# A change to a kernel

A Trainium2 kernel in raw Bass. Each change is traced through the code before it is run; then its result is given, and at the end why.

## The inputs

From the reference program:

~~~python
kernel_name = 'mk_xattn_ffn_d1_seqx_r4_1186a9'
~~~

The reference program's inputs, by name, type and shape:

~~~text
x: float32 [8, 256, 256]
ctx_1024: float32 [8, 77, 256]
mask_BxSxS2_ik1: int32 [8, 256, 77]
L0_xattn_gamma: float32 [256]
L0_xattn_beta: float32 [256]
L0_ffn_w_gate: float32 [256, 8]
L0_ffn_w_gate_up: float32 [8, 256, 2048]
L0_ffn_w_down: float32 [8, 1024, 256]
~~~

## The kernel

This version passes the check below. Parts that the changes do not touch are left out, as marked.

~~~python
from contextlib import ExitStack
import concourse.bass as bass
from concourse import mybir
F32 = mybir.dt.float32
F32R = mybir.dt.float32r
BF16 = mybir.dt.bfloat16
F16 = mybir.dt.float16
I32 = mybir.dt.int32
ALU = mybir.AluOpType
ACT = mybir.ActivationFunctionType
X = mybir.AxisListType.X
P = 128
OFF = -1e36
LOWEST = -3e38
TINY = 1.2e-38
EPS = 1e-5
def block_count(tokens, experts):
    return (2 * tokens - experts) // P + experts
def build(nc, x, ctx, mask, gamma, beta, w_gate, w_gate_up, w_down, out):
    B, S, D = x.shape
    T = ctx.shape[1]
    E, _, F2 = w_gate_up.shape
    F = F2 // 2
    KD = D // P
    TOK = B * S
    NT = TOK // P
    TPB = S // P
    NBLK = block_count(TOK, E)
    HALF = F // 2
    CH = HALF // P
    TE = T + E
    PIECE = 4 * D
    PIECES = (KD * F2 + F // P * D) // PIECE
    GU = KD * F2 // PIECE
    RAW = 3
    ROW = D + E
    BY_ACT = NT - 1
    MASKED = -2.0 ** 119
    ROUND = 1.5 * 2.0 ** 30
    QUOTA = 2
    PAIRS = B // 2
    FULL = TOK // P
    REGION = FULL * P
    VAL = D + 1 + E
    EPS_COL = 16.0 * EPS ** 0.5
    COLS = NBLK + FULL + 1
    GROUPS = [range(0, 4), range(4, 8), range(8, NT - 2), range(NT - 2, NT)]
# ... lines 48 to 53 left out
    rows_d = nc.dram_tensor("rows_d", (TOK + 1 + P, ROW), F32).ap()
    rows_t = rows_d[1:TOK + 1, :].rearrange("(b p j) d -> p b (j d)", b=B, j=TPB)
    with ExitStack() as stack:
        def sb(name, shape, dt=F32):
            return stack.enter_context(nc.sbuf_tensor(name, shape, dt))
        def sem(name):
            return stack.enter_context(nc.semaphore(name))
        ident = sb("ident", [P, P])
        before = sb("before", [P, P], BF16)
# ... lines 63 to 164 left out
        def place_sel(t):
            return (place_early if t < NT // 2 else place_late)[:, 2 * t % NT:2 * t % NT + 2, :]
        ban = sb("ban", [P, NT, T], BF16)
        bank = [stack.enter_context(nc.psum_tensor(f"bank{i}", [P, 512], F32)) for i in range(8)]
# ... lines 169 to 184 left out
        def over_e(ap, n):
            return ap.unsqueeze(2).to_broadcast([P, n, E])
        def over_t(ap, n):
            return ap.unsqueeze(1).to_broadcast([P, n, E])
        def tiles(b):
            return slice(TPB * b, TPB * (b + 1))
        def span(g):
            return slice(g[0], g[-1] + 1)
# ... lines 193 to 295 left out
        def arrival(b, s):
            return 8 * (b - s) + 16
        def later(b, n):
            return not isinstance(b, int) or b >= n
        def split_high(eng, c):
            eng.wait_ge(raw_in, 16 * (c + 1))
            eng.activation(w2[:, bass.ds(c % (2 * PIECES), 1), :, 0, :].rearrange("p a g d -> p (a g) d"),
                           raw[:, bass.ds(c % RAW, 1)].rearrange("p a g d -> p (a g) d"), ACT.Copy).then_inc(w_hi, 1)
        def split_low(eng, c):
            eng.wait_ge(w_hi, c + 1)
            piece = w2[:, bass.ds(c % (2 * PIECES), 1)]
            eng.tensor_tensor(piece[:, :, :, 1, :].rearrange("p a g d -> p (a g) d"),
                              raw[:, bass.ds(c % RAW, 1)].rearrange("p a g d -> p (a g) d"),
                              piece[:, :, :, 0, :].rearrange("p a g d -> p (a g) d").bitcast(F32),
                              ALU.subtract).then_inc(w_lo, 1)
        def pieces_due(eng, b):
            lo = eng.value_load(split_t[0:1, bass.ds(b, 1)], min_val=PIECES, max_val=PIECES * E)
            hi = eng.value_load(split_t[0:1, bass.ds(b + 1, 1)], min_val=PIECES, max_val=PIECES * E)
            return lo, hi
        def split_due(eng, pieces, split):
            lo, hi = pieces
            with eng.If(lo < hi):
                with eng.Fori(lo, hi) as c:
                    split(eng, c)
# ... lines 320 to 322 left out
            def load_x(b):
                sp.dma_start(x_sb[:, tiles(b), 0:D], x_t[:, b]).then_inc(x_in[b], 16)
# ... lines 325 to 358 left out
            sp.dma_start(out[TOK:TOK + P, :], empty[:, 0:D]).then_inc(spare_out, 16)
            for b in range(B):
                if b < B - 1:
                    sp.wait_ge(x1_set, b + 1)
                else:
                    sp.wait_ge(x1_last, 1)
                if b == B - 1:
                    sp.wait_ge(z_last, TPB)
                sp.dma_start(rows_t[:, b, :], x_sb[:, tiles(b), :].rearrange("p j d -> p (j d)")).then_inc(rows_out, 16)
                sp.dma_start(out_t[:, b], x_sb[:, tiles(b), 0:D]).then_inc(x1_out, 16)
                if 4 <= b < 4 + PIECES - RAW:
                    load_piece(0, RAW + b - 4)
            with sp.Fori(1, E) as e:
                for i in range(PIECES):
                    load_piece(e, i)
        @block.gpsimd
        def _(pool):
            pool.memset(ident[:], 0.0).then_inc(zeroed, 1)
            pool.memset(before[:], 0.0).then_inc(zeroed, 1)
            pool.memset(ident_b[:], 0.0).then_inc(zeroed, 1)
            pool.memset(up_to[:], 1.0).then_inc(zeroed, 1)
            pool.memset(least[:], 0.0).then_inc(zeroed, 1)
            pool.memset(ones[:], 1.0).then_inc(const, 1)
            pool.memset(ones_f[:], 1.0).then_inc(const, 1)
            pool.memset(neg_half[:], -0.5).then_inc(const, 1)
            pool.wait_ge(zeroed, 5)
            pool.affine_select(out=ident[:], in_=ident[:], compare_op=ALU.not_equal, fill=1.0, base=0,
                               pattern=[[-1, P]], channel_multiplier=1).then_inc(const, 1)
            def x_rstd(i):
                pool.wait_ge(var1, i + 1)
                pool.tensor_tensor(rstd[:, 4 * i:4 * (i + 1)], var_eps[:, 4 * i:4 * (i + 1)], neg_half[:, 0:4],
                                   ALU.pow).then_inc(rstd1, 1)
            def scales(b):
                pool.wait_ge(squared, TPB * (b + 1))
                pool.tensor_tensor(att_scale[:, tiles(b)], att_var[:, tiles(b)], neg_half[:, 0:TPB], ALU.pow).then_inc(att_scale_set, 1)
            def x1(b):
                pool.wait_ge(scaled_set, TPB * (b + 1))
                pool.wait_ge(x_gate_set, b + 1)
                pool.tensor_tensor(x_sb[:, tiles(b), :], scaled[:, b % 2], x_sb[:, tiles(b), :], ALU.add).then_inc(x1_set, 1)
            pool.affine_select(out=ident_b[:], in_=ident_b[:], compare_op=ALU.not_equal, fill=1.0, base=0,
                               pattern=[[-1, P]], channel_multiplier=1).then_inc(const, 1)
            pool.affine_select(out=before[:], in_=before[:], compare_op=ALU.is_ge, fill=1.0, base=0,
                               pattern=[[-1, P]], channel_multiplier=1).then_inc(const, 1)
            pool.memset(vals[:, :, 0:1], EPS_COL).then_inc(eps_col_set, 1)
            pool.affine_select(out=up_to[:], in_=up_to[:], compare_op=ALU.is_ge, fill=0.0, base=0,
                               pattern=[[1, E], [-1, E]], channel_multiplier=0).then_inc(const, 1)
            pool.affine_select(out=least[:], in_=least[:], compare_op=ALU.is_ge, fill=TINY, base=-1,
                               pattern=[[1, E], [-1, E]], channel_multiplier=0).then_inc(const, 1)
            pool.iota(neg_count[:], pattern=[[-1, P]], base=0, channel_multiplier=0,
                      allow_small_or_imprecise_dtypes=True).then_inc(const, 1)
            pool.iota(count_hi[:], pattern=[[P, P]], base=int(ROUND), channel_multiplier=0,
                      allow_small_or_imprecise_dtypes=True).then_inc(const, 1)
            pool.memset(begin[:], 0.0).then_inc(begin_set, 1)
            pool.wait_ge(begin_set, 1)
            pool.iota(begin[:, 0:NT * E].rearrange("p (n e) -> p n e", e=E), pattern=[[0, NT], [REGION // P, E]], base=0,
                      channel_multiplier=0, allow_small_or_imprecise_dtypes=True).then_inc(begin_set, 1)
            pool.iota(number[:].rearrange("p (b j) -> p b j", j=TPB), pattern=[[S, B], [1, TPB]], base=1, channel_multiplier=TPB,
                      allow_small_or_imprecise_dtypes=True).then_inc(const, 1)
            pool.iota(neg_number[:].rearrange("p (b j) -> p b j", j=TPB), pattern=[[-S, B], [-1, TPB]], base=-1,
                      channel_multiplier=-TPB, allow_small_or_imprecise_dtypes=True).then_inc(const, 1)
            pool.memset(gamma_b[:, D:ROW], 1.0).then_inc(const, 1)
            pool.iota(spare_no[:], pattern=[[0, 1]], base=TOK + 1, channel_multiplier=1,
                      allow_small_or_imprecise_dtypes=True).then_inc(const, 1)
            pool.iota(warm_i[:], pattern=[[0, 1]], base=0, channel_multiplier=1).then_inc(warm_i_set, 1)
            pool.iota(block_start[:], pattern=[[P, NBLK]], base=0, channel_multiplier=0,
                      allow_small_or_imprecise_dtypes=True).then_inc(const, 1)
            pool.memset(packed[:], 0.0).then_inc(packed_zero, 1)
            pool.memset(empty[:], 0.0).then_inc(empty_set, 1)
            pool.wait_ge(const, 15)
            pool.wait_ge(centred_set, 1)
            pool.tensor_copy(ctxT[:, :, :, T:TE], wg_sb[:, :, 0, :].unsqueeze(1).to_broadcast([P, B, KD, E])).then_inc(ctxw_set, 1)
            x_rstd(0)
            x_rstd(1)
            scales(0)
            x_rstd(2)
            x1(0)
            scales(1)
            x_rstd(3)
            for b in range(2, B):
                x1(b - 1)
                scales(b)
            def gather(b, at):
                if b >= 2:
                    pool.wait_ge(tokT_ps, b - 1)
                    pool.wait_ge(lead_set, b - 1)
                pool.indirect_dma_start(
                    out=tok[:, b % 2, :], out_offset=None,
                    in_=rows_d, in_offset=bass.IndirectOffsetOnAxis(ap=at, axis=0)).then_inc(tok_in[b % 2], 16)
            def add_beta(b):
                pool.wait_ge(beta_in, 16)
                pool.wait_ge(tok_in[b % 2], arrival(b, b % 2))
                pool.tensor_tensor(tok[:, b % 2, 0:D], tok[:, b % 2, 0:D], beta_b[:], ALU.add).then_inc(tok_beta, 1)
            def row_scale(b):
                pool.wait_ge(row_var_set, b + 1)
                s = b % 2
                pool.tensor_tensor(row_rstd[:, s:s + 1], row_var[:, s:s + 1], neg_half[:, 0:1], ALU.pow).then_inc(row_rstd_set, 1)
            def add(b):
                pool.wait_ge(y_set, b + 1)
                if b > 0:
                    pool.wait_ge(added, 16 * b)
                pool.indirect_dma_start(
                    out=out, out_offset=bass.IndirectOffsetOnAxis(ap=out_i[:, b:b + 1], axis=0),
                    in_=y_sb[:, b % 2, :], in_offset=None, compute_op=ALU.add).then_inc(added, 16)
            pool.wait_ge(rows_spare, 32)
            pool.wait_ge(warm_i_set, 1)
            pool.indirect_dma_start(
                out=warm_row[:], out_offset=None,
                in_=w_gate, in_offset=bass.IndirectOffsetOnAxis(ap=warm_i[:, 0:1], axis=0)).then_inc(warm_in, 16)
            pool.wait_ge(rows_out, 16 * B)
            pool.wait_ge(gather_0_set, 1)
            gather(0, gather_0[:, 0:1])
            row_scale(0)
            pool.wait_ge(gather_set, 1)
            gather(1, gather_i[:, 1:2])
            pool.wait_ge(tok_beta, 1)
            add_beta(1)
            row_scale(1)
            gather(2, gather_i[:, 2:3])
            add_beta(2)
            row_scale(2)
            pool.wait_ge(warm_in, 16)
            pool.wait_ge(out_set, 1)
            pool.wait_ge(x1_out, 16 * B)
            pool.wait_ge(spare_out, 16)
            for b in range(1, NBLK):
                if b + 2 < NBLK:
                    gather(b + 2, gather_i[:, b + 2:b + 3])
                    add_beta(b + 2)
                add(b - 1)
                if b + 2 < NBLK:
                    row_scale(b + 2)
            add(NBLK - 1)
            pool.wait_ge(added, 16 * NBLK)
        @block.vector
        def _(dve):
            done = {route: 0, tables: 0, index: 0}
            def after(chain):
                dve.wait_ge(chain, done[chain])
            def step(chain, ins):
                ins.then_inc(chain, 1)
                done[chain] += 1
            def ctx_means(i, b0, b1):
                dve.wait_ge(ctx_in[min(i, 1)], 16)
                dve.tensor_reduce(ctx_sum[:, b0:b1], vals[:, b0:b1, 1:D + 1], X, ALU.add).then_inc(ctx_sum_set, 1)
                dve.wait_ge(ctx_sum_set, i + 1)
                dve.tensor_scalar(ctx_mean[:, b0:b1], ctx_sum[:, b0:b1], -1.0 / D, None, ALU.mult).then_inc(ctx_mean_set, 1)
            def bans(i, b0, b1):
                dve.wait_ge(mask_in[i], 16)
                part = slice(TPB * b0, TPB * b1)
                dve.tensor_scalar(ban[:, part, :], cap[:, part, :].bitcast(I32), 0.0, MASKED, ALU.is_equal, ALU.mult).then_inc(ban_set, 1)
            def x_stats(i):
                four = slice(4 * i, 4 * (i + 1))
                for t in range(4 * i, 4 * (i + 1)):
                    if t % TPB == 0:
                        dve.wait_ge(x_in[t // TPB], 16)
                    dve.bn_stats(stats[:, t, :], x_sb[:, t, 0:D]).then_inc(stats1, 1)
                for t in range(4 * i, 4 * (i + 1)):
                    dve.wait_ge(stats1, t + 1)
                    dve.bn_aggr(mv[:, t, :], stats[:, t, :]).then_inc(mv1, 1)
                dve.wait_ge(mv1, 4 * (i + 1))
                dve.tensor_scalar(var_eps[:, four], mv[:, four, 1], EPS, None, ALU.add).then_inc(var1, 1)
            def masked_logits(b):
                dve.wait_ge(logit_ps, b + 1)
                dve.tensor_reduce(most[:, tiles(b)], ps_logit[b % 2][:, :, 0:T], X, ALU.max).then_inc(most_set, 1)
                dve.wait_ge(bias_set, 1)
                dve.tensor_tensor(x_gate[:, tiles(b), :], ps_logit[b % 2][:, :, T:TE], over_t(bias_g[:], TPB),
                                  ALU.add).then_inc(x_gate_set, 1)
                dve.wait_ge(most_set, b + 1)
                dve.wait_ge(rstd1, b // 2 + 1)
                dve.scalar_tensor_tensor(out=neg_max[:, tiles(b)], in0=most[:, tiles(b)], scalar=-1.0, in1=rstd[:, tiles(b)],
                                         op0=ALU.mult, op1=ALU.mult).then_inc(masked, 1)
            def last_gates():
                b = B - 1
                dve.wait_ge(att_scale_set, b + 1)
                dve.wait_ge(att_ps, TPB * (b + 1))
                dve.wait_ge(x_gate_set, b + 1)
                for t in range(TPB * b, TPB * (b + 1)):
                    dve.scalar_tensor_tensor(out=z[:, t, :], in0=ps_att[t % 3][:, D + 1:VAL], scalar=att_scale[:, t:t + 1],
                                             in1=x_gate[:, t, :], op0=ALU.mult, op1=ALU.add).then_inc(z_last, 1)
            def scaled_values(b, j):
                t = TPB * b + j
                dve.wait_ge(gamma_in, 16)
                dve.wait_ge(att_scale_set, b + 1)
                dve.wait_ge(att_ps, t + 1)
                if b >= 2:
                    dve.wait_ge(x1_set, b - 1)
                dve.scalar_tensor_tensor(out=scaled[:, b % 2, j, :], in0=ps_att[t % 3][:, 1:VAL], scalar=att_scale[:, t:t + 1],
                                         in1=gamma_b[:], op0=ALU.mult, op1=ALU.mult).then_inc(scaled_set, 1)
            def choose(g):
                n, part = len(g), span(g)
                zs = z[:, part, :]
                if g[-1] < NT - TPB:
                    dve.wait_ge(x1_set, g[-1] // TPB + 1)
                else:
                    dve.wait_ge(z_last, TPB)
                step(route, dve.tensor_tensor(versus[:, 0:n], zs.unsqueeze(2).to_broadcast([P, n, E, E]),
                                              zs.unsqueeze(3).to_broadcast([P, n, E, E]), ALU.subtract))
                after(route)
                step(route, dve.tensor_tensor(beaten[:, 0:n], versus[:, 0:n], least[:].unsqueeze(1).to_broadcast([P, n, E, E]),
                                              ALU.is_ge))
                after(route)
                step(route, dve.tensor_reduce(losses[:, part, :], beaten[:, 0:n], X, ALU.add))
                after(route)
                dve.tensor_scalar(chosen[:, part, :], losses[:, part, :], 1.5, None, ALU.is_lt).then_inc(chosen_set, 1)
            def slots(i, g):
                n, part = len(g), span(g)
                dve.wait_ge(chosen_set, i + 1)
                dve.wait_ge(rank_ps, i + 1)
                dve.tensor_tensor(slot_c[:, part, :], ps_rank[:, part, :], chosen[:, part, :], ALU.mult).then_inc(rank_read, 1)
                dve.wait_ge(rank_read, i + 1)
                step(route, dve.tensor_reduce(slot[:, part, 1], slot_c[:, part, :], X, ALU.max))
                step(route, dve.tensor_reduce(both[:, part], slot_c[:, part, :], X, ALU.add))
                after(route)
                step(route, dve.tensor_tensor(slot[:, part, 0], both[:, part], slot[:, part, 1], ALU.subtract))
                after(route)
                step(route, dve.tensor_scalar(hi[:, part, :], slot[:, part, :], 0.5 - P / 2, ROUND, ALU.add, ALU.add))
                after(route)
                dve.scalar_tensor_tensor(out=neg_lo[:, part, :], in0=hi[:, part, :], scalar=-ROUND, in1=slot[:, part, :],
                                         op0=ALU.add, op1=ALU.subtract).then_inc(parts_set, 1)
            def select(g):
                n, part = len(g), span(g)
                after(route)
                dve.tensor_tensor(token_sel[:, 2 * g[0]:2 * (g[-1] + 1), :].rearrange("p (n c) q -> p n c q", c=2),
                                  count_hi[:].unsqueeze(1).unsqueeze(1).to_broadcast([P, n, 2, P]),
                                  hi[:, part, :].unsqueeze(3).to_broadcast([P, n, 2, P]), ALU.is_equal).then_inc(token_set, 1)
            def last_places():
                dve.wait_ge(parts_set, len(GROUPS))
                for t in range(BY_ACT, NT):
                    for c in range(2):
                        dve.tensor_scalar(place_sel(t)[:, c, :], neg_count[:], neg_lo[:, t, c:c + 1], number[:, t:t + 1], ALU.is_equal, ALU.mult
                                          ).then_inc(last_place, 1)
            def row_stats(b, s, e):
                own = tok[:, s, bass.ds(D + e, 1)]
                if isinstance(b, int) and b == 0:
                    dve.wait_ge(tok_in[0], 16)
                    dve.wait_ge(beta_in, 16)
                    dve.tensor_tensor(tok[:, 0, 0:D], tok[:, 0, 0:D], beta_b[:], ALU.add).then_inc(tok_beta, 1)
                dve.wait_ge(tok_beta, b + 1)
                dve.bn_stats(row_stat[:, s, :], tok[:, s, 0:D]).then_inc(row_stats_set, 1)
                dve.max(top[:, s, :], tok[:, s, D:ROW]).then_inc(top_set, 1)
                dve.wait_ge(row_stats_set, b + 1)
                if not isinstance(b, int):
                    dve.sem_inc(row_seen, 1)
                dve.bn_aggr(row_mv[:, s, :], row_stat[:, s, :]).then_inc(row_mv_set, 1)
                dve.wait_ge(top_set, b + 1)
                dve.tensor_scalar(other[:, s:s + 1], own, top[:, s, 0:1], top[:, s, 1:2], ALU.subtract, ALU.subtract).then_inc(other_set, 1)
                dve.wait_ge(row_mv_set, b + 1)
                dve.tensor_scalar(tok[:, s, 0:D], tok[:, s, 0:D], row_mv[:, s, 0:1], None, ALU.subtract).then_inc(tok_set, 1)
                if later(b, 2):
                    dve.wait_ge(row_rstd_set, b - 1)
                dve.tensor_scalar(row_var[:, s:s + 1], row_mv[:, s, 1:2], EPS, None, ALU.add).then_inc(row_var_set, 1)
                dve.wait_ge(other_set, b + 1)
                dve.tensor_scalar(lead[:, s:s + 1], own, other[:, s:s + 1], 0.5, ALU.add, ALU.mult).then_inc(lead_set, 1)
            ends_row = ends[0:1, 0:E - 1].unsqueeze(1).to_broadcast([1, NBLK, E - 1])
            def block_experts():
                after(tables)
                start_row = block_start[:].unsqueeze(2).to_broadcast([1, NBLK, E - 1])
                step(tables, dve.tensor_tensor(past[:], start_row, ends_row, ALU.is_ge))
                after(tables)
                step(tables, dve.tensor_reduce(expert_f[:], past[:], X, ALU.add))
                after(tables)
                step(tables, dve.tensor_copy(expert_t[:], expert_f[:]))
            ctx_means(0, 0, 2)
            dve.wait_ge(colsum_ps, 1)
            dve.scalar_tensor_tensor(out=wg_sb[:, :, 0, :], in0=ps_colsum.unsqueeze(1).to_broadcast([P, KD, E]), scalar=-1.0 / D,
                                     in1=w_gate_sb[:], op0=ALU.mult, op1=ALU.add).then_inc(centred_set, 1)
            dve.wait_ge(centred_set, 1)
            dve.wait_ge(cols_in, 32 * KD)
            dve.scalar_tensor_tensor(out=wg_sb[:, :, 1, :], in0=wg_sb[:, :, 0, :], scalar=16.0,
                                     in1=gamma_c[:].unsqueeze(2).to_broadcast([P, KD, E]), op0=ALU.mult, op1=ALU.mult).then_inc(wg_set, 1)
            dve.tensor_tensor(wg_sb[:, :, 2, :], wg_sb[:, :, 0, :], beta_c[:].unsqueeze(2).to_broadcast([P, KD, E]),
                              ALU.mult).then_inc(wg_set, 1)
            ctx_means(1, 2, 4)
            bans(0, 0, 2)
            x_stats(0)
            dve.wait_ge(bias_ps, 1)
            dve.tensor_copy(bias_g[:], ps_bias).then_inc(bias_set, 1)
            masked_logits(0)
            ctx_means(2, 4, B)
            bans(1, 2, B)
            for i in range(B + 1):
                if i >= 2:
                    scaled_values(i - 2, 0)
                    scaled_values(i - 2, 1)
                if i + 1 < B:
                    masked_logits(i + 1)
                if i < 3:
                    x_stats(i + 1)
                if 3 <= i < 6:
                    split_low(dve, i - 3)
                if i == 5:
                    choose(GROUPS[0])
                if i == 6:
                    choose(GROUPS[1])
                if i == 7:
                    slots(0, GROUPS[0])
                    select(GROUPS[0])
            slots(1, GROUPS[1])
            select(GROUPS[1])
            choose(GROUPS[2])
            last_gates()
            scaled_values(B - 1, 0)
            scaled_values(B - 1, 1)
            slots(2, GROUPS[2])
            choose(GROUPS[3])
            dve.wait_ge(scaled_set, NT)
            dve.tensor_tensor(x_sb[:, tiles(B - 1), 0:D], scaled[:, (B - 1) % 2, :, 0:D], x_sb[:, tiles(B - 1), 0:D], ALU.add).then_inc(x1_last, 1)
            select(GROUPS[2])
            slots(3, GROUPS[3])
            select(GROUPS[3])
            last_places()
            step(tables, dve.tensor_scalar(count_up[:], ps_count, float(P - 1), None, ALU.add))
            after(tables)
            step(tables, dve.tensor_scalar(blocks_i[:], count_up[:], P.bit_length() - 1, None, ALU.arith_shift_right))
            dve.wait_ge(token_ps, len(GROUPS))
            step(index, dve.tensor_scalar(spare_0[:], ps_token[:, 0:1], 0.0, spare_no[:], ALU.is_equal, ALU.mult))
            after(index)
            dve.tensor_tensor(gather_0[:], ps_token[:, 0:1], spare_0[:], ALU.add).then_inc(gather_0_set, 1)
            after(tables)
            step(tables, dve.tensor_scalar(padded[:], blocks_i[:], float(P), float(P), ALU.mult, ALU.max))
            after(tables)
            step(tables, dve.tensor_tensor(cum_part[:], up_to[:], padded[:].unsqueeze(1).to_broadcast([P, E, E]), ALU.mult))
            after(tables)
            step(tables, dve.tensor_reduce(ends[:], cum_part[:], X, ALU.add))
            after(tables)
            step(tables, dve.tensor_tensor(start_f[:], ends[:], padded[:], ALU.subtract))
            after(tables)
            dve.tensor_scalar(start_i[:], start_f[:], 1.0 / P, None, ALU.mult).then_inc(start_set, 1)
            block_experts()
            split_low(dve, 3)
            row_stats(0, 0, 0)
            def tok_low(b, s):
                dve.wait_ge(tokT_hi_set, b + 1)
                dve.tensor_tensor(tokT_lo[:, s], ps_tokT.rearrange("p (k c) -> p k c", k=KD), tokT_hi[:, s].bitcast(F32),
                                  ALU.subtract).then_inc(tokT_lo_set, 1)
            def gate_half(b, s, h):
                dve.wait_ge(gated_set, 2 * b + h + 1)
                if later(b, 1):
                    dve.wait_ge(aT_ps, 2 * b + h - 1)
                dve.scalar_tensor_tensor(out=act[:, h, :], in0=ps_u[h][:, :], scalar=row_rstd[:, s:s + 1], in1=gated[:, h, :],
                                         op0=ALU.mult, op1=ALU.mult).then_inc(act_set, 1)
            def act_low(b, h):
                dve.wait_ge(aT_hi_set, 2 * b + h + 1)
                dve.tensor_tensor(aT_lo[:, h], ps_aT[h][:, :].rearrange("p (k c) -> p k c", k=CH), aT_hi[:, h].bitcast(F32),
                                  ALU.subtract).then_inc(aT_lo_set, 1)
            def weighted(b, s):
                dve.wait_ge(share_beta_set, b + 1)
                dve.wait_ge(down_done, 2 * b + 2)
                if later(b, 1):
                    dve.wait_ge(y_set, b)
                dve.scalar_tensor_tensor(out=y_low[:], in0=ps_y[:, D:2 * D], scalar=share_at[:, s:s + 1], in1=share_beta[:, s, :],
                                         op0=ALU.mult, op1=ALU.add).then_inc(y_low_set, 1)
                if later(b, 2):
                    dve.wait_ge(added, 16 * (b - 1))
                dve.wait_ge(y_low_set, b + 1)
                dve.scalar_tensor_tensor(out=y_sb[:, s, :], in0=ps_y[:, 0:D], scalar=share_at[:, s:s + 1],
                                         in1=y_low[:], op0=ALU.mult, op1=ALU.add).then_inc(y_set, 1)
            def expert_of(b):
                return dve.value_load(expert_t[0:1, bass.ds(b, 1)], min_val=0, max_val=E - 1)
            def experts(b, s, last=False, ahead=True):
                gate_half(b, s, 0)
                act_low(b - 1, 1)
                if not last:
                    tok_low(b + 1, 1 - s)
                    pieces = pieces_due(dve, b)
                gate_half(b, s, 1)
# ... lines 725 to 756 left out
            step(tables, dve.tensor_tensor(due[:, 0, :], due[:, 0, :], due[:, 1, :], ALU.add))
            after(tables)
            step(tables, dve.tensor_tensor(due[:, 0, 0:NBLK - 1], due[:, 0, 0:NBLK - 1], due[:, 3, 1:NBLK], ALU.max))
            after(tables)
            step(tables, dve.tensor_tensor(split_t[:, 1:NBLK + 1], due[:, 0, :], due[:, 2, :], ALU.min))
            after(tables)
            dve.memset(split_t[:, 0:1], PIECES).then_inc(tables_set, 1)
            gate_half(0, 0, 0)
            row_stats(1, 1, expert_of(1))
            tok_low(1, 1)
            gate_half(0, 0, 1)
            act_low(0, 0)
            split_low(dve, PIECES - 1)
            row_stats(2, 0, expert_of(2))
            split_due(dve, pieces_due(dve, 0), split_low)
            experts(1, 1)
            experts(2, 0)
            with dve.Fori(1, NBLK // 2 - 1) as i:
                experts(2 * i + 1, 1)
                experts(2 * i + 2, 0)
            experts(NBLK - 2, 1, ahead=False)
            experts(NBLK - 1, 0, last=True, ahead=False)
            act_low(NBLK - 1, 1)
            weighted(NBLK - 1, 0)
        @block.scalar
        def _(act_e):
            act_e.dma_start(vals[:, 0:2, 1:D + 1], ctx_t[:, 0:2, :]).then_inc(ctx_in[0], 16)
            act_e.dma_start(vals[:, 2:B, 1:D + 1], ctx_t[:, 2:B, :]).then_inc(ctx_in[1], 16)
            act_e.dma_start(cap[:, 0:4, :].rearrange("p (b j) t -> p b (j t)", j=TPB).bitcast(I32), mask_t[:, 0:2, :]).then_inc(mask_in[0], 16)
            def centre(b):
                act_e.wait_ge(ctx_mean_set, min(b // 2, 2) + 1)
                act_e.activation(vals[:, b, 1:D + 1], vals[:, b, 1:D + 1], ACT.Identity, bias=ctx_mean[:, b:b + 1]).then_inc(vals_set, 1)
            def copy_ctxT(g):
                act_e.wait_ge(ctxT_ps, g + 1)
                act_e.activation(ctxT[:, 2 * g:2 * g + 2, :, 0:T], ps_ctxT, ACT.Copy, scale=1.0 / 16).then_inc(ctxT_set, 1)
            def copy_ctxg(g):
                act_e.wait_ge(ctxg_ps, g + 1)
                act_e.activation(vals[:, 2 * g:2 * g + 2, D + 1:VAL], ps_ctxg, ACT.Copy).then_inc(ctxg_set, 1)
            def copy_xT(b):
                act_e.wait_ge(xT_ps, b + 1)
                if b >= 2:
                    act_e.wait_ge(logit_ps, b - 1)
                act_e.activation(xT[:, b % 2], ps_xT[b % 2], ACT.Copy).then_inc(xT_set, 1)
            def exps(b):
                act_e.wait_ge(masked, b + 1)
                act_e.wait_ge(x_gate_set, b + 1)
                for j in range(TPB):
                    t = TPB * b + j
                    act_e.activation(probs[:, b % 2, j, :], ps_logit[b % 2][:, j, 0:T], ACT.Exp, bias=neg_max[:, t:t + 1],
                                     scale=rstd[:, t:t + 1]).then_inc(probs_set, 1)
            def copy_pT(b):
                act_e.wait_ge(pT_ps, b + 1)
                if b >= 2:
                    act_e.wait_ge(att_ps, TPB * (b - 1))
                act_e.activation(probsT[:, b % 2], ps_pT[b % 2], ACT.Copy).then_inc(pT_set, 1)
            def square(t):
                act_e.wait_ge(att_ps, t + 1)
                if t >= 2:
                    act_e.wait_ge(squared, t - 1)
                act_e.activation(tok[:, t % 2, 0:D + 1], ps_att[t % 3][:, 0:D + 1], ACT.Square, scale=1.0 / 16,
                                 accum_out=att_var[:, t:t + 1]).then_inc(squared, 1)
            act_e.dma_start(cap[:, 4:NT, :].rearrange("p (b j) t -> p b (j t)", j=TPB).bitcast(I32), mask_t[:, 2:B, :]).then_inc(mask_in[1], 16)
            act_e.dma_start(gamma_b[:, 0:D], gamma.partition_broadcast(P)).then_inc(gamma_in, 16)
            centre(0)
            centre(1)
            copy_xT(0)
            copy_ctxT(0)
            copy_ctxg(0)
            centre(2)
            centre(3)
            copy_xT(1)
            for i in range(B + 1):
                g = i // 2 + 1
                if i >= 1:
                    copy_pT(i - 1)
                if i < B:
                    exps(i)
                if i + 2 < B:
                    copy_xT(i + 2)
                if g < PAIRS:
                    if i % 2 == 0:
                        copy_ctxT(g)
                    else:
                        copy_ctxg(g)
                if 1 <= i < 3:
                    centre(2 * i + 2)
                    centre(2 * i + 3)
                if i >= 1:
                    square(TPB * (i - 1))
                    square(TPB * (i - 1) + 1)
                if 2 <= i < 5:
                    split_high(act_e, i - 2)
            def places(i, g):
                act_e.wait_ge(parts_set, i + 1)
                for t in g:
                    for c in range(2):
                        act_e.activation(place_sel(t)[:, c, :], neg_count[:], ACT.Abs, bias=neg_lo[:, t, c:c + 1], scale=-1.0
                                         ).then_inc(apart_set, 1)
                for t in g:
                    part = place_sel(t)
                    act_e.wait_ge(apart_set, 2 * (t + 1))
                    act_e.activation(part, part, ACT.Relu, bias=number[:, t:t + 1], scale=neg_number[:, t:t + 1]).then_inc(place_set, 1)
            places(0, GROUPS[0])
            places(1, GROUPS[1])
            places(2, GROUPS[2])
            places(3, range(GROUPS[3][0], BY_ACT))
            for c in range(3, PIECES):
                split_high(act_e, c)
            act_e.activation(silu_ready[:], neg_half[:, 0:1], ACT.Silu)
            act_e.wait_ge(packed_zero, 1)
            act_e.wait_ge(gather_0_set, 1)
            act_e.activation(packed[:, 0:FULL], ps_token[:, 0:FULL], ACT.Copy).then_inc(packed_set, 1)
            act_e.wait_ge(start_set, 1)
            firsts = [act_e.value_load(start_i[0:1, e:e + 1], min_val=1, max_val=NBLK - 1) for e in range(1, E)]
            def pack(e):
                act_e.wait_ge(packed_set, e)
                act_e.activation(packed[:, bass.ds(firsts[e - 1], FULL)], ps_token[:, e * FULL:(e + 1) * FULL], ACT.Copy).then_inc(packed_set, 1)
            def tok_high(b, s):
                act_e.wait_ge(tokT_ps, b + 1)
                act_e.activation(tokT_hi[:, s], ps_tokT.rearrange("p (k c) -> p k c", k=KD), ACT.Copy).then_inc(tokT_hi_set, 1)
            def silu(b, s, h):
                act_e.wait_ge(gu_ps, 2 * b + h + 1)
                act_e.wait_ge(row_rstd_set, b + 1)
                if later(b, 1):
                    act_e.wait_ge(act_set, 2 * b + h - 1)
                act_e.activation(gated[:, h, :], ps_g[h][:, :], ACT.Silu, scale=row_rstd[:, s:s + 1]).then_inc(gated_set, 1)
            def act_high(b, h):
                act_e.wait_ge(aT_ps, 2 * b + h + 1)
                if later(b, 1):
                    act_e.wait_ge(down_done, 2 * b + h - 1)
                act_e.activation(aT_hi[:, h], ps_aT[h][:, :].rearrange("p (k c) -> p k c", k=CH), ACT.Copy).then_inc(aT_hi_set, 1)
            def weigh(b, s):
                act_e.wait_ge(lead_set, b + 1)
                if later(b, 2):
                    act_e.wait_ge(y_set, b - 1)
                act_e.activation(odds[:, s:s + 1], lead[:, s:s + 1], ACT.Tanh, scale=row_rstd[:, s:s + 1]).then_inc(odds_set, 1)
                act_e.wait_ge(odds_set, b + 1)
                act_e.activation(share_at[:, s:s + 1], odds[:, s:s + 1], ACT.Copy, bias=0.5, scale=0.5).then_inc(share_set, 1)
                act_e.wait_ge(share_set, b + 1)
                act_e.activation(share_beta[:, s, :], beta_b[:], ACT.Copy, scale=share_at[:, s:s + 1]).then_inc(share_beta_set, 1)
            def experts(b, s, last=False):
                silu(b, s, 0)
                act_high(b - 1, 1)
                weigh(b, s)
                if not last:
                    tok_high(b + 1, 1 - s)
                    pieces = pieces_due(act_e, b)
                silu(b, s, 1)
                act_high(b, 0)
                if not last:
                    split_due(act_e, pieces, split_high)
            tok_high(0, 0)
            for e in range(1, E):
                pack(e)
            silu(0, 0, 0)
            weigh(0, 0)
            tok_high(1, 1)
            silu(0, 0, 1)
            act_high(0, 0)
            act_e.wait_ge(tables_set, 1)
            split_due(act_e, pieces_due(act_e, 0), split_high)
# ... lines 918 to 926 left out
        def _(pe):
            def spin(n, to):
                for _ in range(n):
                    pe.matmul(to[:, :].rearrange("p (a c) -> p a c", a=4), ones[:], ones[:].unsqueeze(1).to_broadcast([P, 4, P]),
                              start=True, stop=True)
            def turn_ctx(g):
                pe.wait_ge(vals_set, 2 * (g + 1))
                if g > 0:
                    pe.wait_ge(ctxg_set, g)
                    spin(1, bank[7])
                for b in range(2):
                    for k in range(KD):
                        ins = pe.transpose(ps_ctxT[:, b, k, :], vals[:, 2 * g + b, 1 + k * P:1 + (k + 1) * P], ident[0:T, 0:T])
                ins.then_inc(ctxT_ps, 1)
            def gate_ctx(g):
                pe.wait_ge(ctxT_set, g + 1)
                pe.wait_ge(wg_set, 2)
                for b in range(2):
                    for k in range(KD):
                        ins = pe.matmul(ps_ctxg[:, b, :], ctxT[:, 2 * g + b, k, 0:T], wg_sb[:, k, 1, :], start=(k == 0), stop=(k == KD - 1))
                ins.then_inc(ctxg_ps, 1)
            def turn_x(b):
                pe.wait_ge(x_in[b], 16)
                if b >= 2:
                    pe.wait_ge(xT_set, b - 1)
                    spin(1, bank[b % 2])
                for j in range(TPB):
                    for k in range(KD):
                        ins = pe.transpose(ps_xT[b % 2][:, KD * j + k, :], x_sb[:, TPB * b + j, k * P:(k + 1) * P], ident[:])
                ins.then_inc(xT_ps, 1)
            def logits(b):
                pe.wait_ge(xT_set, b + 1)
                pe.wait_ge(ctxT_set, b // 2 + 1)
                pe.wait_ge(ctxw_set, 1)
                pe.wait_ge(ban_set, min(b // 2, 1) + 1)
                if b >= 2:
                    pe.wait_ge(pT_set, b - 1)
                    spin(1, bank[2 + b % 2])
                for j in range(TPB):
                    for k in range(KD):
                        pe.matmul(ps_logit[b % 2][:, j, :], xT[:, b % 2, KD * j + k, :], ctxT[:, b, k, :],
                                  start=(k == 0), stop=False, skip_group_check=True)
                    ins = pe.matmul(ps_logit[b % 2][:, j, 0:T], ident_b[:], ban[:, TPB * b + j, :], start=False, stop=True,
                                    skip_group_check=True)
                ins.then_inc(logit_ps, 1)
            def turn_probs(b):
                pe.wait_ge(probs_set, TPB * (b + 1))
                for j in range(TPB):
                    ins = pe.transpose(ps_pT[b % 2][:, j, :], probs[:, b % 2, j, :], ident[:])
                ins.then_inc(pT_ps, 1)
            def values(b):
                pe.wait_ge(pT_set, b + 1)
                pe.wait_ge(ctxg_set, b // 2 + 1)
                pe.wait_ge(eps_col_set, 1)
                pe.wait_ge(bias_set, 1)
                for j in range(TPB):
                    t = TPB * b + j
                    if t >= 3:
                        pe.wait_ge(scaled_set, t - 2)
                        pe.wait_ge(squared, t - 2)
                    spin(1, bank[4 + t % 3])
                    pe.matmul(ps_att[t % 3], probsT[:, b % 2, j, :], vals[:, b, :], start=True, stop=True).then_inc(att_ps, 1)
            def ranks(i, g):
                if i == 0:
                    pe.wait_ge(begin_set, 2)
                    pe.wait_ge(ctxg_set, PAIRS)
                    pe.matmul(bank[7][:, 0:(NT + 1) * E], ones_f[:], begin[:], start=True, stop=True, skip_group_check=True)
                else:
                    pe.wait_ge(rank_read, i)
                pe.wait_ge(chosen_set, i + 1)
                for t in g:
                    pe.matmul(ps_rank[:, t, :], before[:], chosen[:, t, :], start=False, stop=True, skip_group_check=True)
                    ins = pe.matmul(ps_rank[:, t + 1:NT + 1, :], ones[:], chosen[:, t, :].unsqueeze(1).to_broadcast([P, NT - t, E]),
                                    start=False, stop=True, skip_group_check=True)
                ins.then_inc(rank_ps, 1)
            def tokens(i, g):
                pe.wait_ge(token_set, i + 1)
                for t in g:
                    if t < BY_ACT:
                        pe.wait_ge(place_set, t + 1)
                    else:
                        pe.wait_ge(last_place, 2 * (t - BY_ACT + 1))
                    for c in range(2):
                        ins = pe.matmul(ps_token, place_sel(t)[:, c, :], token_sel[:, 2 * t + c, :], start=(t == 0 and c == 0), stop=True,
                                        skip_group_check=True)
                ins.then_inc(token_ps, 1)
            pe.wait_ge(const, 5)
            spin(12, bank[0])
            pe.wait_ge(wg_in, 16)
            for k in range(KD):
                ins = pe.matmul(ps_colsum, ones_f[:], w_gate_sb[:, k, :], start=(k == 0), stop=(k == KD - 1))
            ins.then_inc(colsum_ps, 1)
            turn_x(0)
            turn_ctx(0)
            pe.wait_ge(wg_set, 2)
            for k in range(KD):
                ins = pe.matmul(ps_bias, ones_f[:], wg_sb[:, k, 2, :], start=(k == 0), stop=(k == KD - 1))
            ins.then_inc(bias_ps, 1)
            turn_x(1)
            gate_ctx(0)
            logits(0)
            for i in range(B + 1):
                g = i // 2 + 1
                if i + 2 < B:
                    turn_x(i + 2)
                if i >= 1:
                    values(i - 1)
                if g < PAIRS and i % 2 == 0:
                    turn_ctx(g)
                if i + 1 < B:
                    logits(i + 1)
                if g < PAIRS and i % 2 == 1:
                    gate_ctx(g)
                if i < B:
                    turn_probs(i)
                if i == 6:
                    ranks(0, GROUPS[0])
                if i == 7:
                    ranks(1, GROUPS[1])
            pe.wait_ge(token_set, 1)
            spin(3, bank[1])
            pe.wait_ge(token_set, 2)
            spin(3, bank[1])
            ranks(2, GROUPS[2])
            pe.wait_ge(z_last, TPB)
            spin(3, bank[1])
            pe.wait_ge(scaled_set, NT)
            spin(3, bank[1])
            tokens(0, GROUPS[0])
            tokens(1, GROUPS[1])
            pe.wait_ge(rank_read, 3)
            spin(4, bank[1])
            ranks(3, GROUPS[3])
            spin(4, bank[1])
            tokens(2, GROUPS[2])
            spin(2, bank[1])
            tokens(3, GROUPS[3])
            spin(4, bank[1])
            pe.wait_ge(gather_0_set, 1)
            spin(4, bank[1])
            pe.wait_ge(start_set, 1)
            spin(6, bank[1])
            pe.wait_ge(w_lo, 4)
            spin(3, bank[1])
            pe.wait_ge(tok_in[0], 16)
            spin(2, bank[1])
            pe.wait_ge(row_stats_set, 1)
            spin(2, bank[1])
            def turn_tok(b, s):
                pe.wait_ge(tok_set, b + 1)
                if later(b, 1):
                    pe.wait_ge(tokT_lo_set, b)
                for k in range(KD):
                    ins = pe.transpose(ps_tokT[:, k * P:(k + 1) * P], tok[:, s, k * P:(k + 1) * P], ident[:])
                ins.then_inc(tokT_ps, 1)
            def gate_up(b, s, h, place):
                if h == 0:
                    pe.wait_ge(tokT_lo_set, b + 1)
                if later(b, 1):
                    pe.wait_ge(act_set, 2 * b + h - 1)
                for k in range(KD):
                    if not later(b, 1) and h == 0:
                        pe.wait_ge(w_lo, (k + 1) * (GU // KD))
                    for tokens_, part in ((tokT_hi, 0), (tokT_hi, 1), (tokT_lo, 0)):
                        for half, ps in ((0, ps_g[h]), (1, ps_u[h])):
                            w = w2[:, bass.ds(place + k * (GU // KD) + half, 1), 2 * h:2 * h + 2, part, :]
                            ins = pe.matmul(ps[:, :], tokens_[:, s, k, :], w.rearrange("p a g d -> p (a g) d"),
                                            start=(k == 0 and tokens_ is tokT_hi and part == 0),
                                            stop=(k == KD - 1 and tokens_ is tokT_lo))
                ins.then_inc(gu_ps, 1)
            def turn_act(b, h):
                pe.wait_ge(act_set, 2 * b + h + 1)
                if later(b, 1):
                    pe.wait_ge(aT_lo_set, 2 * b + h - 1)
                for c in range(CH):
                    ins = pe.transpose(ps_aT[h][:, c * P:(c + 1) * P], act[:, h, c * P:(c + 1) * P], ident[:])
                ins.then_inc(aT_ps, 1)
            def down(b, h, place):
                pe.wait_ge(aT_lo_set, 2 * b + h + 1)
                if h == 0 and later(b, 1):
                    pe.wait_ge(y_set, b)
                for c in range(CH):
                    w = w2[:, bass.ds(place + GU + h, 1), c, :, :]
                    pe.matmul(ps_y[:, :], aT_hi[:, h, c, :], w.rearrange("p a t d -> p (a t d)"),
                              start=(h == 0 and c == 0), stop=False, skip_group_check=True)
                    ins = pe.matmul(ps_y[:, 0:D], aT_lo[:, h, c, :], w[:, :, 0, :].rearrange("p a d -> p (a d)"),
                                    start=False, stop=(h == 1 and c == CH - 1), skip_group_check=True)
                ins.then_inc(down_done, 1)
            def place_of(b):
                return pe.value_load(place_t[0:1, bass.ds(b, 1)], min_val=0, max_val=PIECES)
            def weights_there(b):
                pe.wait_ge(w_lo, pe.value_load(weights_t[0:1, bass.ds(b, 1)], min_val=PIECES, max_val=PIECES * E))
# ... lines 1119 to 1154 left out
_INS = ["x", "ctx_1024", "mask_BxSxS2_ik1", "L0_xattn_gamma", "L0_xattn_beta", "L0_ffn_w_gate", "L0_ffn_w_gate_up",
        "L0_ffn_w_down"]
def kernel(**inputs):
# ... lines 1158 to 1162 left out
    for name in _INS:
        a = np.ascontiguousarray(inputs[name])
        arrays[f"in_{name}"] = a
        args.append(nc.dram_tensor(f"in_{name}", a.shape, mybir.dt.from_np(a.dtype), kind="ExternalInput").ap())
    B, S, D = inputs["x"].shape
    out = nc.dram_tensor("out", (B * S + P, D), F32, kind="ExternalOutput").ap()
# ... lines 1169 to 1172 left out
~~~

## The check

Each version is built for the chip and then run in the instruction-level simulator with its race detector on. The run must end, and the outputs must be finite and agree with the reference within bounds. A version can fail by a data race, a semaphore race, a deadlock, NaN or inf, wrong values, a read of memory that it has not written, or a refusal by the build. The simulator fills memory that was never written with NaN and refuses most reads of bytes that still belong to an earlier tile.

## Change 1, to the kernel above

~~~diff
--- before.py
+++ after.py
@@ -427,14 +427,10 @@
             pool.wait_ge(const, 15)
             pool.wait_ge(centred_set, 1)
             pool.tensor_copy(ctxT[:, :, :, T:TE], wg_sb[:, :, 0, :].unsqueeze(1).to_broadcast([P, B, KD, E])).then_inc(ctxw_set, 1)
-            x_rstd(0)
-            x_rstd(1)
+            for i in range(B // 2):
+                x_rstd(i)
             scales(0)
-            x_rstd(2)
-            x1(0)
-            scales(1)
-            x_rstd(3)
-            for b in range(2, B):
+            for b in range(1, B):
                 x1(b - 1)
                 scales(b)
             def gather(b, at):
@@ -636,21 +632,21 @@
             masked_logits(0)
             ctx_means(2, 4, B)
             bans(1, 2, B)
-            for i in range(B + 1):
-                if i >= 2:
-                    scaled_values(i - 2, 0)
-                    scaled_values(i - 2, 1)
+            for i in range(B + 2):
+                if i >= 3:
+                    scaled_values(i - 3, 0)
+                    scaled_values(i - 3, 1)
                 if i + 1 < B:
                     masked_logits(i + 1)
                 if i < 3:
                     x_stats(i + 1)
                 if 3 <= i < 6:
                     split_low(dve, i - 3)
-                if i == 5:
+                if i == 6:
                     choose(GROUPS[0])
-                if i == 6:
+                if i == 7:
                     choose(GROUPS[1])
-                if i == 7:
+                if i == 8:
                     slots(0, GROUPS[0])
                     select(GROUPS[0])
             slots(1, GROUPS[1])
@@ -825,14 +821,17 @@
             centre(2)
             centre(3)
             copy_xT(1)
-            for i in range(B + 1):
+            for i in range(B + 2):
                 g = i // 2 + 1
-                if i >= 1:
+                if 1 <= i <= B:
                     copy_pT(i - 1)
                 if i < B:
                     exps(i)
                 if i + 2 < B:
                     copy_xT(i + 2)
+                if i >= 2:
+                    square(TPB * (i - 2))
+                    square(TPB * (i - 2) + 1)
                 if g < PAIRS:
                     if i % 2 == 0:
                         copy_ctxT(g)
@@ -841,9 +840,6 @@
                 if 1 <= i < 3:
                     centre(2 * i + 2)
                     centre(2 * i + 3)
-                if i >= 1:
-                    square(TPB * (i - 1))
-                    square(TPB * (i - 1) + 1)
                 if 2 <= i < 5:
                     split_high(act_e, i - 2)
             def places(i, g):
@@ -1025,12 +1021,12 @@
             turn_x(1)
             gate_ctx(0)
             logits(0)
-            for i in range(B + 1):
+            for i in range(B + 2):
                 g = i // 2 + 1
                 if i + 2 < B:
                     turn_x(i + 2)
-                if i >= 1:
-                    values(i - 1)
+                if i >= 2:
+                    values(i - 2)
                 if g < PAIRS and i % 2 == 0:
                     turn_ctx(g)
                 if i + 1 < B:
@@ -1039,9 +1035,9 @@
                     gate_ctx(g)
                 if i < B:
                     turn_probs(i)
-                if i == 6:
+                if i == 7:
                     ranks(0, GROUPS[0])
-                if i == 7:
+                if i == 8:
                     ranks(1, GROUPS[1])
             pe.wait_ge(token_set, 1)
             spin(3, bank[1])
~~~

### Trace

1. Hunks in diff order.
 - Pool: all four `x_rstd(i)` now precede `scales(0)`, then `x1(b-1)`, `scales(b)` for b = 1..7. Touches rstd1, var1, att_scale_set, squared, x1_set, scaled_set.
 - DVE loop: 10 trips. `scaled_values(i - 3)` replaces `i - 2`; choose/slots/select of groups 0 and 1 move one trip later. Touches scaled[b%2], ps_att[t%3], ps_rank.
 - ACT loop: 10 trips. `copy_pT` is bounded by `1 <= i <= B`; `square` serves batch i-2 and moves ahead of copy_ctxT/copy_ctxg/centre.
 - PE loop: 10 trips. `values(i - 2)`; ranks(0) at i=7, ranks(1) at i=8.

2. Sizes. The old Pool code calls x_rstd 0..3, four tiles each, and `TPB * b + j` with j in 0..1 fits groups up to NT = 16. So B = 8, TPB = 2, PAIRS = 4, and `range(B // 2)` issues the same four calls. PE values covers 0..7 at i = 2..9; squares cover t = 0..15; copy_pT covers 0..7 at i = 1..8; DVE loop covers scaled_values 0..6, and `scaled_values(B - 1, ...)` remains after it. Nothing is dropped or doubled, so final semaphore totals are unchanged.

3. Can Pool stall on x_rstd(3) before scales(0)? It waits `var1 >= 4`, from x_stats(3) at DVE i=2. Earlier on DVE are masked_logits(1..3), which need logit_ps up to 4 and rstd1 up to 2; x_rstd(1) gives the latter after x_stats(1) at i=0. No scaled_values precedes x_stats(3), since the first is at i=3. logit_ps 4 is logits(3) at PE i=2, behind values(0), whose t = 0,1 miss `if t >= 3`. No cycle.

4. First trips on PE and ACT.
 - PE i=0: turn_x(2), turn_ctx(1), logits(1), turn_probs(0). PE i=1: turn_x(3), logits(2) (pT_set ≥ 1), gate_ctx(1), turn_probs(1).
 - ACT i=0: exps(0), copy_xT(2), copy_ctxT(1). ACT i=1: copy_pT(0), exps(1), copy_xT(3) (logit_ps ≥ 2), copy_ctxg(1), centre(4), centre(5).
 - PE i=2: turn_x(4) needs xT_set 3, given at ACT i=0; values(0) needs pT_set 1 and ctxg_set 1; turn_ctx(2) needs vals_set 6 and ctxg_set 2, both from ACT i=1; logits(3) needs pT_set 2.
 - ACT i=2: copy_pT(1), exps(2), copy_xT(4), square(0), square(1), then copy_ctxT(2). Does the moved square block the ctxT copy that PE wants? square(1) needs att_ps 2, and values(0) is issued before turn_ctx(2) on PE, so it arrives without that copy.

5. Trip 3, the first bank reuse. values(1), t=3 reuses bank 4 and waits `scaled_set >= 1` and `squared >= 1`. scaled_values(0,0) is the first work of DVE i=3 and needs att_scale_set 1: scales(0), after squared 2 (ACT i=2) and x_rstd(3) (DVE i=2). All are upstream of PE i=3. Next logits(4) needs pT_set 3: copy_pT(2) at ACT i=3 needs `att_ps >= 2`, done at PE i=2. It also needs ctxT_set 3 from ACT i=2. masked_logits(4) follows scaled_values(0) on DVE, which does not need logits(4). split_low(0) needs w_hi 1, issued at ACT i=2.

6. Middle trip 5. PE values(3): t=6 needs scaled_set 4 (DVE i=4); t=7 needs scaled_set 5, which is scaled_values(2,0), first at DVE i=5. That waits x1_set 1 and att_scale_set 3; Pool gets there through x1(0), scales(1), x1(1), scales(2), needing scaled_set 4 and squared 6. square(5) is at ACT i=4, fed by values(2) at PE i=4, whose t=5 needs scaled_set 3 from DVE i=4. All earlier. At ACT i=5, squares 6 and 7 precede copy_ctxg(3); gate_ctx(3) comes after values(3) on PE, and values(3) needs only ctxg_set 2. split_low(2) at DVE i=5 uses split_high(2) at ACT i=4. It closes.

7. Groups and ranks.
 - choose(0), DVE i=6: x1_set 2, needing scaled_set 4. choose(1), i=7: x1_set 4, so scaled_set 8, given by scaled_values(3) at i=6; Pool also passes scales(3) with squared 8 from ACT i=5.
 - ranks(0), PE i=7, after values(5): t=11 needs scaled_set 9, the first work of DVE i=7, then chosen_set 1 from i=6. ctxg_set 4 came at ACT i=5, so the `begin` matmul into bank 7 follows its last ACT read.
 - slots(0), DVE i=8, is after scaled_values(5); rank_ps 1 came from PE i=7. PE i=8 values(6): t=13 needs scaled_set 11, which is scaled_values(5,0), placed before slots(0). Then ranks(1) waits rank_read 1 from slots(0), and chosen_set 2 from i=7. No cycle.

8. Last trip. PE i=9: t=15 needs scaled_set 13: scaled_values(6,0) at DVE i=9, behind slots(0)/select(0), which need only ranks(0). It needs att_scale_set 7: squared 14 from ACT i=8, fed by values(6) at PE i=8, and Pool's x1(5) with scaled_set 12. After the DVE loop slots(1) uses rank_ps 2, choose(2) uses x1_set 7 (scaled_set 14), and last_gates uses att_scale_set 8, from squared 16 at ACT i=9. PE's `token_set` 1 and 2 follow. ACT's places(0) waits parts_set 1 from DVE i=8. The tail drains.

9. Does the longer life of batch data race with a two-slot buffer?
 - probsT: copy_pT(b) waits `att_ps >= TPB * (b - 1)`, so values(b-2) has finished reading that slot.
 - probs: exps(b) follows copy_pT(b-1) on ACT, whose pT_ps wait covers turn_probs(b-2).
 - scaled: `x1_set >= b - 1` covers the read in x1(b-2).
 - tok scratch: square waits `squared >= t - 1`.
 - ps_att: three banks, with both readers waited on before spin and matmul write. The PSUM page of the Trainium skill raises an error for two engines on one bank and quadrant at once, including different addresses, so the wait must cover the spin also; it stands before it.

10. Did any block rely on a wait that moved away with values? At PE i=1, logits(2) formerly followed values(0) with its pT_set, ctxg_set and bias_set waits. logits(2) keeps `pT_set >= 1`; pT_set follows exps(0), which waits `masked` and `x_gate_set`, so both DVE reads of ps_logit[0] are done. gate_ctx(1) has `ctxT_set >= 2`, and turn_ctx(1) already waited ctxg_set 1 before touching bank 7. values still holds bias_set before its first spin.

11. x1 writes x_sb: could x_stats or turn_x still read it? x1(0) needs scaled_set 2, later in DVE order than x_stats(3), whose own results must be waited for by x_rstd(3) before scales(0). turn_x(b) precedes att_ps for b. rstd values written early by Pool go to disjoint columns and stay waited by rstd1. Closed.

12. Any storage sharing for place_early, versus and token_sel is in omitted lines. Relative to scaled_values and squares, the choose, select and places calls keep their former positions, so printed lines show no new overlap. load_piece is partly omitted; its printed calls are unchanged.

13. Weighing: all ten trips can be ordered, counts match, and no slot is reused without a wait. The riskiest new access is values(b) reading probsT one trip later while copy_pT(b+2) wants the slot; `act_e.wait_ge(att_ps, TPB * (b - 1))` closes it. The forecast is a pass.

Verdict before the run: it passes the check (chance of passing: 91 in 100).

### Result

The version passed the check.

## Why change 1 passed

A near version deadlocked:

~~~text
DeadlockException: Deadlock detected!
simulate(): machine quiescent with 7 timeline(s) still parked — deadlock:
  Core 0: PE waits for DVE, DVE waits for PE.
  The program has branches, so an instruction said to be still to come may never run.
  Core 0: PE is stuck at I-2981 (EventSemaphore, just before kernel.py:926): scaled_set (Sem157) is 0 and must be >= 1. DVE I-1003 (TensorScalarPtr, kernel.py:541) would add 1, but comes 5 instructions after I-994, where DVE is stuck; 15 more instructions would add to it.
[cut]
~~~

From that version to this one:

~~~diff
--- before.py
+++ after.py
@@ -634,9 +634,9 @@
             bans(1, 2, B)
             for i in range(B + 2):
-                if i + 1 < B:
-                    masked_logits(i + 1)
                 if i >= 3:
                     scaled_values(i - 3, 0)
                     scaled_values(i - 3, 1)
+                if i + 1 < B:
+                    masked_logits(i + 1)
                 if i < 3:
                     x_stats(i + 1)
~~~

The place that could most easily have broken is DVE trip i=3, where `values` first reuses a bank. At PE i=3 `values(1)` comes before `logits(4)`, and t=3 stops at `pe.wait_ge(scaled_set, t - 2)`, that is `scaled_set` 1. DVE gives it in `scaled_values(0, 0)`. In this version that call is the first work of trip 3, and its needs lie upstream: `att_ps` 1 from `values(0)` at PE i=2, and `att_scale_set` 1 from `scales(0)`. Then `logits(4)` can issue and `masked_logits(4)` gets `logit_ps` 5.

The near version put `masked_logits(i + 1)` first. At i=3 it needs `logit_ps` 5 while PE is held in `values(1)`: a cycle. The message agrees: PE stuck, `scaled_set` "is 0 and must be >= 1", and the incrementing instruction I-1003 comes "5 instructions after I-994, where DVE is stuck". The printed message does not name DVE's wait; `dve.wait_ge(logit_ps, b + 1)` in `masked_logits(4)` is the likely one. The single difference between the versions is the order of these calls.

The rule comes from the code's waits and each engine's program order; the message confirms it.

On a chip. No chip run of this version is shown, and a pass in the simulator leaves that open.

The trace in hindsight. Step 5 decided it: "masked_logits(4) follows scaled_values(0) on DVE, which does not need logits(4)" names exactly the order that the near version reverses, and the recount gives t=3, `scaled_set` 1, `pT_set` 3 and `ctxT_set` 3. Steps 6 to 8 carry the same order to the last trip, where t=15 needs `scaled_set` 13 from `scaled_values(6, 0)`. The pass settles, for the simulator, the doubt over shared storage in step 12, which rested partly on left-out lines. The bank assignments in steps 5, 7, 9 and 10 were inferred from the printed `spin` targets, since the `ps_` definitions are left out.

To carry over. When a software pipeline is deepened by a trip, take the first trip that reuses a bank and check, on each engine, that the call freeing the bank stands before any wait on work that the producer issues after the reuse.
